# A change to a kernel

A Trainium2 kernel in raw Bass. Each change is traced through the code before it is run; then its result is given, and at the end why.

## The inputs

From the reference program:

~~~python
kernel_name = 'mk_xattn_ffn_d1_seqx_r8_41d876'
~~~

The reference program's inputs, by name, type and shape:

~~~text
x: float32 [4, 256, 256]
ctx_1024: float32 [4, 256, 128]
L0_xattn_in_proj_w: float32 [256, 128]
L0_xattn_conv_w: float32 [256, 4]
L0_xattn_conv_b: float32 [256]
L0_xattn_x_proj_w: float32 [40, 256]
L0_xattn_dt_proj_w: float32 [256, 8]
L0_xattn_dt_proj_b: float32 [256]
L0_xattn_A_log: float32 [256, 16]
L0_xattn_D: float32 [256]
L0_ffn_wg: float32 [8, 256]
L0_ffn_gate_w: float32 [8, 256, 512]
L0_ffn_up_w: float32 [8, 256, 512]
L0_ffn_down_w: float32 [8, 512, 256]
L0_ffn_shared_gate_w: float32 [256, 512]
L0_ffn_shared_up_w: float32 [256, 512]
L0_ffn_shared_down_w: float32 [512, 256]
~~~

## The kernel

This version passes the check below.

~~~python
from contextlib import ExitStack
import concourse.bass as bass
from concourse import mybir
F32 = mybir.dt.float32
F32R = mybir.dt.float32r
BF16 = mybir.dt.bfloat16
I32 = mybir.dt.int32
ALU = mybir.AluOpType
ACT = mybir.ActivationFunctionType
AX_X = mybir.AxisListType.X
P = 128
B = 4
L = 256
TL = L // P
G = 2
GB = B // G
T = GB * L
TT = T // P
DM = 128
H = 256
KH = H // P
NS = 16
DR = 8
DC = 4
I = 512
E = 8
EPS = 1e-5
IC = I // P
X = E + 1
SLOTS = X * IC
UNITS = NS * KH
PAIR = 2 * IC
MATS = 3
MAT_COLS = KH * I
GATE, UP, DOWN = range(MATS)
BC = 2 * NS
PARTS = 3
SEED = 0x5F3759DF
assert UNITS == (E // 2) * PAIR and (I // P) * H == MAT_COLS
C_IDENT = 0
C_RANK = C_IDENT + P
C_SEL = C_RANK + E
C_CONVB = C_SEL + BC
C_DTB = C_CONVB + KH
C_ALOG = C_DTB + KH
C_D = C_ALOG + KH * NS
C_INW = C_D + KH
C_XPW = C_INW + H
C_WG = C_XPW + KH * (DR + PARTS * BC)
C_TAPS = C_WG + KH * E
C_END = C_TAPS + DC * H
def build(nc, x, ctx_t, params, dt_w, weights, out):
    with ExitStack() as stack:
        def sb(name, shape, dt=F32):
            return stack.enter_context(nc.sbuf_tensor(name, shape, dt))
        def ps(name, shape):
            return stack.enter_context(nc.psum_tensor(name, shape, F32))
        def sem(name):
            return stack.enter_context(nc.semaphore(name))
        w_raw = [sb(f"w_raw{m}", [P, MAT_COLS]) for m in range(MATS)]
        w_hi = [[sb(f"w_hi{i}{m}", [P, MAT_COLS], F32R) for m in range(MATS)] for i in range(2)]
        w_lo = [[sb(f"w_lo{i}{m}", [P, MAT_COLS], F32R) for m in range(MATS)] for i in range(2)]
        par = sb("par", [P, C_END])
        dtw = sb("dtw", [DR, H])
        x_sb = sb("x_sb", [P, B, TL, H])
        ctx_sb = sb("ctx_sb", [P, B, DC - 1 + L])
        sel = sb("sel", [PARTS * BC, BC], BF16)
        convb = sb("convb", [P, KH])
        a_neg = sb("a_neg", [P, KH, NS])
        bufs = [sb(f"buf{i}", [P, KH, T]) for i in range(4)]
        conv_h, tanh_u, z, tanh_z = bufs
        step_v, step_abs, step_e, step_w = bufs[0], bufs[1], sb("step_e", [P, KH, T]), bufs[1]
        step_ln = sb("step_ln", [P, KH, T])
        rows = [sb(f"rows{g}", [PARTS * BC, T], BF16) for g in range(G)]
        row_rest = sb("row_rest", [PARTS * BC, T])
        row_mid = sb("row_mid", [PARTS * BC, T], BF16)
        dt_rows = sb("dt_rows", [DR, T])
        u = [sb(f"u{g}", [P, KH, T]) for g in range(G)]
        delta = [sb(f"delta{g}", [P, KH, T]) for g in range(G)]
        du = [sb(f"du{g}", [P, KH, T]) for g in range(G)]
        gate2 = [sb(f"gate2{g}", [P, KH, T]) for g in range(G)]
        decay = [sb(f"decay{i}", [P, GB, L]) for i in range(2)]
        drive = sb("drive", [P, T])
        state = sb("state", [P, T])
        part = [sb(f"part{i}", [P, T]) for i in range(2)]
        y_acc = sb("y_acc", [P, KH, T])
        yg = sb("yg", [P, KH, T])
        x2 = yg[:, :, :].rearrange("p k t -> p (k t)").rearrange("p (t h) -> p t h", t=TT)
        x2_s = step_ln
        x2_hi = [sb(f"x2_hi{g}", [P, KH, T], F32R) for g in range(G)]
        x2_lo = [sb(f"x2_lo{g}", [P, KH, T], F32R) for g in range(G)]
        stats = sb("stats", [P, TT, 6])
        mv = sb("mv", [P, TT, 2])
        ve = sb("ve", [P, TT])
        yi = sb("yi", [P, TT], I32)
        nr = sb("nr", [P, TT])
        logit = sb("logit", [P, TT, E])
        prob = sb("prob", [P, TT, E])
        pick = sb("pick", [P, TT, E])
        pick2 = sb("pick2", [P, TT, E])
        rest = sb("rest", [P, TT, E])
        small = sb("small", [P, 6, TT])
        wts = sb("wts", [P, TT, E])
        tanh_g = [sb(f"tanh_g{i}", [P, T]) for i in range(2)]
        gated = sb("gated", [P, T])
        hid = [sb(f"hid{i}", [P, T]) for i in range(2)]
        hid_hi = [sb(f"hid_hi{i}", [P, T], F32R) for i in range(2)]
        hid_lo = [sb(f"hid_lo{i}", [P, T], F32R) for i in range(2)]
        in_wk = sb("in_wk", [P, DC, H])
        ident = par[:, C_IDENT:C_IDENT + P]
        rank = par[:, C_RANK:C_RANK + E]
        dt_b = par[:, C_DTB:C_DTB + KH]
        d_skip = par[:, C_D:C_D + KH]
        in_w = par[:, C_INW:C_INW + H]
        xp_w = par[:, C_XPW:C_WG].rearrange("p (k c) -> p k c", k=KH)
        wg = par[:, C_WG:C_TAPS].rearrange("p (k e) -> p k e", k=KH)
        taps = par[:, C_TAPS:C_END].rearrange("p (j e) -> p j e", j=DC)
        ps_gate = [ps(f"ps_gate{i}", [P, T]) for i in range(2)]
        ps_up = [ps(f"ps_up{i}", [P, T]) for i in range(2)]
        ps_y = [ps(f"ps_y{i}", [P, TT // 2, H]) for i in range(2)]
        ps_b = ps("ps_b", [P, T])
        ps_c = ps("ps_c", [P, T])
        ps_m = [ps_b, ps_c]
        par_in, x0_in, rest_in = sem("par_in"), sem("x0_in"), sem("rest_in")
        w_in = [sem(f"w_in{m}") for m in range(MATS)]
        setup_pool, setup_exp, setup_dve = sem("setup_pool"), sem("setup_exp"), sem("setup_dve")
        conv_done = sem("conv_done")
        conv_taken = sem("conv_taken")
        u_done = sem("u_done")
        xdbl_done = sem("xdbl_done")
        dt_rows_done = sem("dt_rows_done")
        rows_hi_done = sem("rows_hi_done")
        rows_done = sem("rows_done")
        dtp_done = sem("dtp_done")
        abs_done = sem("abs_done")
        step_exp_done = sem("step_exp_done")
        step_w_done = sem("step_w_done")
        ln_done = sem("ln_done")
        delta_done = sem("delta_done")
        du_done = sem("du_done")
        z_done = sem("z_done")
        tanh_z_done = sem("tanh_z_done")
        gate2_done = sem("gate2_done")
        acc_ready = sem("acc_ready")
        yg_done = sem("yg_done")
        yt_done = sem("yt_done")
        x2_done = sem("x2_done")
        x2t_done = sem("x2t_done")
        x2_s_done = sem("x2_s_done")
        x2_hi_done = sem("x2_hi_done")
        x2_lo_done = sem("x2_lo_done")
        logits_done = sem("logits_done")
        shifted = sem("shifted")
        exp_done = sem("exp_done")
        out_stored = sem("out_stored")
        pre_link = sem("pre_link")
        post_link = sem("post_link")
        bc_done = sem("bc_done")
        decay_done = sem("decay_done")
        drive_done = sem("drive_done")
        scan_done = sem("scan_done")
        part_done = sem("part_done")
        sum_done = sem("sum_done")
        gu_done = sem("gu_done")
        tanh_done = sem("tanh_done")
        gated_done = sem("gated_done")
        hid_done = sem("hid_done")
        hid_hi_done = sem("hid_hi_done")
        hid_lo_done = sem("hid_lo_done")
        down_done = sem("down_done")
        w_hi_done = sem("w_hi_done")
        split_done = sem("split_done")
        y_taken = sem("y_taken")
        block = stack.enter_context(nc.Block())
        def split_jobs(r, last):
            at = r % IC
            if at == 0 and last < 2:
                return [(1, DOWN)]
            if at >= 2 and last < 1:
                return [(2, at - 2)]
            return []
        @block.sync
        def _(sp):
            x_tiles = x.rearrange("b (t p) h -> p b t h", p=P)
            out_tiles = out.rearrange("b (t p) h -> p b t h", p=P)
            pad = DC - 1
            sp.dma_start(par[:, :], params).then_inc(par_in, 16)
            sp.dma_start(dtw[:, :], dt_w).then_inc(par_in, 16)
            sp.dma_start(ctx_sb[:, 0:GB, pad:], ctx_t[:, 0:GB, :]).then_inc(x0_in, 16)
            sp.dma_start(x_sb[:, 0:GB].rearrange("p b t h -> p (b t) h"),
                         x_tiles[:, 0:GB].rearrange("p b t h -> p (b t) h")).then_inc(x0_in, 16)
            sp.dma_start(ctx_sb[:, GB:B, pad:], ctx_t[:, GB:B, :]).then_inc(rest_in, 16)
            sp.dma_start(x_sb[:, GB:B].rearrange("p b t h -> p (b t) h"),
                         x_tiles[:, GB:B].rearrange("p b t h -> p (b t) h")).then_inc(rest_in, 16)
            def load(n, e, m):
                sp.dma_start(w_raw[m][:, :], weights[e, m]).then_inc(w_in[m], 16)
            for m in range(MATS):
                load(0, 0, m)
            for first, end in ((1, X), (X, G * X)):
                with sp.Fori(first, end) as n:
                    for m in range(MATS):
                        sp.wait_ge(split_done, (n - 1) * MATS + m + 1)
                        load(n, n if first == 1 else n - X, m)
            for g in range(G):
                sp.wait_ge(y_taken, (g + 1) * X + 1)
                for b in range(g * GB, (g + 1) * GB):
                    sp.dma_start(out_tiles[:, b], x_sb[:, b]).then_inc(out_stored, 16)
            sp.wait_ge(out_stored, 16 * B)
        @block.tensor
        def _(pe):
            def convolve(g):
                if g > 0:
                    pe.wait_ge(conv_taken, g)
                for k in range(KH):
                    bank = ps_y[k][:, :, :].rearrange("p t h -> p (t h)")
                    for b in range(GB):
                        for j in range(DC):
                            mm = nc.tensor.matmul(bank[:, b * L:(b + 1) * L], in_wk[:, j, k * P:(k + 1) * P],
                                                  ctx_sb[:, g * GB + b, j:j + L], start=(b == 0 and j == 0),
                                                  stop=(j == DC - 1), skip_group_check=True)
                mm.then_inc(conv_done, 1)
            def x_proj(g):
                pe.wait_ge(u_done, g + 1)
                if g > 0:
                    pe.wait_ge(dt_rows_done, g)
                    pe.wait_ge(rows_done, g)
                for k in range(KH):
                    nc.tensor.matmul(ps_up[1][0:DR, :], xp_w[:, k, 0:DR], u[g][:, k, :],
                                     start=(k == 0), stop=(k == KH - 1))
                for k in range(KH):
                    mm = nc.tensor.matmul(ps_up[0][0:PARTS * BC, :], xp_w[:, k, DR:DR + PARTS * BC], u[g][:, k, :],
                                          start=(k == 0), stop=(k == KH - 1))
                mm.then_inc(xdbl_done, 1)
            def dt_proj(g):
                pe.wait_ge(dt_rows_done, g + 1)
                if g > 0:
                    pe.wait_ge(abs_done, g)
                for k in range(KH):
                    mm = nc.tensor.matmul(ps_gate[k][:, :], dtw[:, k * P:(k + 1) * P], dt_rows[:, :],
                                          start=True, stop=True)
                mm.then_inc(dtp_done, 1)
            def spread(g, n):
                pe.wait_ge(part_done, g * UNITS + n * KH + 2)
                for bank, first in ((ps_b, 0), (ps_c, NS)):
                    mm = nc.tensor.matmul(bank[:, :], sel[:, bass.ds(n + first, 1)].to_broadcast([PARTS * BC, P]),
                                          rows[g][:, :], start=True, stop=True)
                mm.then_inc(bc_done, 1)
            def transpose_y(g):
                pe.wait_ge(yg_done, g + 1)
                for b in range(GB):
                    bank = ps_m[b][:, :].rearrange("p (t h) -> p t h", t=TL)
                    for t in range(TL):
                        for k in range(KH):
                            at = b * L + t * P
                            mm = nc.tensor.transpose(bank[:, t, k * P:(k + 1) * P], yg[:, k, at:at + P], ident)
                mm.then_inc(yt_done, 1)
            def transpose_x2(g):
                pe.wait_ge(x2_done, g + 1)
                for k in range(KH):
                    for t in range(TT):
                        mm = nc.tensor.transpose(ps_m[k][:, t * P:(t + 1) * P], x2[:, t, k * P:(k + 1) * P], ident)
                mm.then_inc(x2t_done, 1)
            def logits(g):
                pe.wait_ge(x2_s_done, g + 1)
                for t in range(TT):
                    for k in range(KH):
                        mm = nc.tensor.matmul(ps_b[:, t * E:(t + 1) * E], x2_s[:, k, t * P:(t + 1) * P],
                                              wg[:, k, :], start=(t == 0 and k == 0), stop=(k == KH - 1),
                                              skip_group_check=True)
                mm.then_inc(logits_done, 1)
            def gate_up(g, p, r):
                c, at, i = g * SLOTS + p * PAIR + r, r % IC, (r // IC + g) % 2
                if at == 0:
                    pe.wait_ge(split_done, expert(g, p, r) * MATS + UP + 1)
                pe.wait_ge(hid_done, c + 1)
                for bank, m in ((ps_gate[r % 2], GATE), (ps_up[r % 2], UP)):
                    todo = [(w, act, k) for w, act in ((w_hi, x2_hi), (w_hi, x2_lo), (w_lo, x2_hi)) for k in range(KH)]
                    for n, (w, act, k) in enumerate(todo):
                        col = k * I + at * P
                        mm = nc.tensor.matmul(bank[:, :], w[i][m][:, col:col + P], act[g][:, k, :],
                                              start=(n == 0), stop=(n == len(todo) - 1))
                mm.then_inc(gu_done, 1)
            def down(g, p, r):
                c, at, i = g * SLOTS + p * PAIR + r, r % IC, (r // IC + g) % 2
                if at == 0:
                    pe.wait_ge(split_done, expert(g, p, r) * MATS + DOWN + 1)
                    pe.wait_ge(y_taken, expert(g, p, r) + 1)
                pe.wait_ge(hid_lo_done, c + 3)
                for t in range(TT):
                    for n, (h, w) in enumerate(((hid_hi, w_hi), (hid_hi, w_lo), (hid_lo, w_hi))):
                        mm = nc.tensor.matmul(ps_y[t // 2][:, t % 2, :], h[r % 2][:, t * P:(t + 1) * P],
                                              w[i][DOWN][:, at * H:(at + 1) * H],
                                              start=(at == 0 and n == 0 and t % 2 == 0),
                                              stop=(at == IC - 1 and n == 2), skip_group_check=True)
                mm.then_inc(down_done, 1)
            def expert(g, p, r):
                return g * X + p * 2 + r // IC
            def pair(g, p):
                for r in range(PAIR):
                    if g == 0 and r % KH == 0:
                        spread(1, p * (PAIR // KH) + r // KH)
                    gate_up(g, p, r + 2)
                    down(g, p, r)
            pe.wait_ge(par_in, 32)
            pe.wait_ge(x0_in, 32)
            pe.wait_ge(setup_dve, 4)
            pe.wait_ge(setup_pool, 5)
            convolve(0)
            pe.wait_ge(rest_in, 32)
            x_proj(0)
            dt_proj(0)
            convolve(1)
            x_proj(1)
            dt_proj(1)
            pe.wait_ge(rows_done, 1)
            with pe.Fori(0, NS) as n:
                spread(0, n)
            transpose_y(0)
            transpose_x2(0)
            logits(0)
            for g in range(G):
                if g == 0:
                    pe.wait_ge(delta_done, G)
                    pe.wait_ge(rows_done, G)
                    pe.wait_ge(shifted, 1)
                pe.wait_ge(x2_lo_done, g + 1)
                gate_up(g, 0, 0)
                gate_up(g, 0, 1)
                pair(g, 0)
                with pe.Fori(1, E // 2) as p:
                    pair(g, p)
                gate_up(g, E // 2, 2)
                down(g, E // 2, 0)
                if g == 0:
                    transpose_y(1)
                gate_up(g, E // 2, 3)
                for r in range(1, IC):
                    down(g, E // 2, r)
                if g == 0:
                    transpose_x2(1)
                    logits(1)
        @block.scalar
        def _(act):
            def take_conv(g):
                act.wait_ge(conv_done, g + 1)
                if g > 0:
                    act.wait_ge(delta_done, g)
                for k in range(KH):
                    bank = ps_y[k][:, :, :].rearrange("p t h -> p (t h)")
                    nc.scalar.activation(conv_h[:, k, :], bank, ACT.Identity, bias=convb[:, k:k + 1], scale=0.5)
                    ins = nc.scalar.activation(tanh_u[:, k, :], bank, ACT.Tanh, bias=convb[:, k:k + 1], scale=0.5)
                ins.then_inc(conv_taken, 1)
            def take_z(g):
                act.wait_ge(z_done, g + 1)
                nc.scalar.activation(tanh_z[:, :, :], z[:, :, :], ACT.Tanh, scale=0.5).then_inc(tanh_z_done, 1)
            def take_rows(g):
                act.wait_ge(xdbl_done, g + 1)
                nc.scalar.copy(dt_rows[:, :], ps_up[1][0:DR, :]).then_inc(dt_rows_done, 1)
                nc.scalar.copy(rows[g][:, :], ps_up[0][0:PARTS * BC, :]).then_inc(rows_hi_done, 1)
            def take_step(g):
                act.wait_ge(dtp_done, g + 1)
                act.wait_ge(u_done, g + 1)
                for k in range(KH):
                    nc.scalar.activation(step_v[:, k, :], ps_gate[k][:, :], ACT.Identity, bias=dt_b[:, k:k + 1])
                    ins = nc.scalar.activation(step_abs[:, k, :], ps_gate[k][:, :], ACT.Abs, bias=dt_b[:, k:k + 1])
                ins.then_inc(abs_done, 1)
                act.wait_ge(abs_done, g + 1)
                nc.scalar.activation(step_e[:, :, :], step_abs[:, :, :], ACT.Exp, scale=-1.0).then_inc(step_exp_done, 1)
                act.wait_ge(step_w_done, g + 1)
                nc.scalar.activation(step_ln[:, :, :], step_w[:, :, :], ACT.Ln).then_inc(ln_done, 1)
            def unit_decay(g, n, k):
                v = g * UNITS + n * KH + k
                act.wait_ge(scan_done, v + 1)
                dst = decay[k][:, :, 1:L]
                nc.scalar.activation(dst, delta[g][:, k, :].rearrange("p (b l) -> p b l", b=GB)[:, :, 1:L], ACT.Exp,
                                     scale=a_neg[:, k, bass.ds(n, 1)]).then_inc(decay_done, 1)
            def take_x2(g):
                act.wait_ge(x2t_done, g + 1)
                for k in range(KH):
                    ins = nc.scalar.copy(x2_s[:, k, :], ps_m[k][:, :])
                ins.then_inc(x2_s_done, 1)
                act.wait_ge(x2_s_done, g + 1)
                nc.scalar.copy(x2_hi[g][:, :, :], x2_s[:, :, :]).then_inc(x2_hi_done, 1)
            def router_exp(g):
                act.wait_ge(shifted, g + 1)
                nc.scalar.activation(prob[:, :, :], logit[:, :, :], ACT.Exp).then_inc(exp_done, 1)
            def split_hi(n, i, m):
                act.wait_ge(w_in[m], (n + 1) * 16)
                if not (isinstance(n, int) and n < 2):
                    if m == DOWN:
                        act.wait_ge(down_done, (n - 1) * IC + 2)
                    else:
                        act.wait_ge(gu_done, (n - 1) * IC)
                nc.scalar.copy(w_hi[i][m][:, :], w_raw[m][:, :]).then_inc(w_hi_done, 1)
            def gate_tanh(g, q, r):
                act.wait_ge(gu_done, g * SLOTS + q + 1)
                nc.scalar.activation(tanh_g[r % 2][:, :], ps_gate[r % 2][:, :], ACT.Tanh, scale=0.5).then_inc(tanh_done, 1)
            def round_hid(g, q, r):
                c = g * SLOTS + q
                act.wait_ge(hid_done, c + 3)
                act.wait_ge(down_done, c + 1)
                nc.scalar.copy(hid_hi[r % 2][:, :], hid[r % 2][:, :]).then_inc(hid_hi_done, 1)
            def slot(g, p, r, last=0, ends=False):
                if g == 0 and last == 0 and not ends:
                    unit_decay(1, p * (PAIR // KH) + r // KH, r % KH)
                if r + 1 < (IC if ends else PAIR + 1):
                    gate_tanh(g, p * PAIR + r + 1, r + 1)
                for ahead, m in split_jobs(r, last):
                    split_hi(g * X + p * 2 + r // IC + ahead, (r // IC + ahead + g) % 2, m)
                round_hid(g, p * PAIR + r, r)
            act.wait_ge(par_in, 32)
            nc.scalar.activation(a_neg[:, :, :], par[:, C_ALOG:C_D].rearrange("p (k n) -> p k n", k=KH),
                                 ACT.Exp).then_inc(setup_exp, 1)
            act.wait_ge(setup_dve, 4)
            act.wait_ge(setup_pool, 5)
            take_conv(0)
            take_z(0)
            take_rows(0)
            take_step(0)
            take_conv(1)
            take_z(1)
            take_rows(1)
            take_step(1)
            with act.Fori(0, NS) as n:
                for k in range(KH):
                    unit_decay(0, n, k)
            for n, m in ((0, GATE), (0, UP), (0, DOWN), (1, GATE), (1, UP)):
                split_hi(n, n, m)
            take_x2(0)
            router_exp(0)
            for g in range(G):
                gate_tanh(g, 0, 0)
                for r in range(PAIR):
                    slot(g, 0, r)
                full = E // 2 if g == 0 else E // 2 - 1
                with act.Fori(1, full) as p:
                    for r in range(PAIR):
                        slot(g, p, r)
                if g == 1:
                    for r in range(PAIR):
                        slot(g, full, r, last=r // IC)
                for r in range(IC):
                    slot(g, E // 2, r, last=0 if g == 0 else 2, ends=True)
                if g == 0:
                    take_x2(1)
                    router_exp(1)
        @block.gpsimd
        def _(pool):
            nc.gpsimd.memset(ctx_sb[:, :, 0:DC - 1], 0.0).then_inc(setup_pool, 1)
            for i in range(2):
                nc.gpsimd.memset(decay[i][:, :, 0:1], 0.0).then_inc(setup_pool, 1)
            pool.wait_ge(par_in, 32)
            nc.gpsimd.tensor_copy(sel[:, :], par[0:PARTS * BC, C_SEL:C_CONVB]).then_inc(setup_pool, 1)
            nc.gpsimd.tensor_tensor(in_wk[:, :, :], taps, in_w.unsqueeze(1).to_broadcast([P, DC, H]),
                                    ALU.mult).then_inc(setup_pool, 1)
            pool.sem_inc(sum_done, 2)
            pool.sem_inc(hid_lo_done, 2)
            def start_sum(g):
                if g > 0:
                    pool.wait_ge(yg_done, g)
                pool.wait_ge(u_done, g + 1)
                nc.gpsimd.tensor_tensor(y_acc[:, :, :], u[g][:, :, :], d_skip.unsqueeze(2).to_broadcast([P, KH, T]),
                                        ALU.mult).then_inc(acc_ready, 1)
                pool.wait_ge(acc_ready, g + 1)
            def add_unit(g, n, k):
                v = g * UNITS + n * KH + k
                pool.wait_ge(part_done, v + 3)
                pool.wait_ge(sum_done, v + 1)
                nc.gpsimd.tensor_tensor(y_acc[:, k, :], y_acc[:, k, :], part[k][:, :], ALU.add).then_inc(sum_done, 1)
            def split_lo(n, i, m):
                pool.wait_ge(w_hi_done, n * MATS + m + 1)
                nc.gpsimd.tensor_tensor(w_lo[i][m][:, :], w_raw[m][:, :], w_hi[i][m][:, :].bitcast(F32),
                                        ALU.subtract).then_inc(split_done, 1)
            def rest_hid(g, q, r):
                pool.wait_ge(hid_hi_done, g * SLOTS + q + 1)
                nc.gpsimd.tensor_tensor(hid_lo[r % 2][:, :], hid[r % 2][:, :], hid_hi[r % 2][:, :].bitcast(F32),
                                        ALU.subtract).then_inc(hid_lo_done, 1)
            def rest_x2(g):
                pool.wait_ge(x2_hi_done, g + 1)
                nc.gpsimd.tensor_tensor(x2_lo[g][:, :, :], x2_s[:, :, :], x2_hi[g][:, :, :].bitcast(F32),
                                        ALU.subtract).then_inc(x2_lo_done, 1)
            def slot(g, p, r, last=0, ends=False):
                for ahead, m in split_jobs(r, last):
                    split_lo(g * X + p * 2 + r // IC + ahead, (r // IC + ahead + g) % 2, m)
                rest_hid(g, p * PAIR + r, r)
                if g == 0 and not ends:
                    add_unit(1, p * (PAIR // KH) + r // KH, r % KH)
            start_sum(0)
            with pool.Fori(0, NS) as n:
                for k in range(KH):
                    add_unit(0, n, k)
            for n, m in ((0, GATE), (0, UP), (0, DOWN), (1, GATE), (1, UP)):
                split_lo(n, n, m)
            start_sum(1)
            rest_x2(0)
            for g in range(G):
                for r in range(PAIR):
                    slot(g, 0, r)
                full = E // 2 if g == 0 else E // 2 - 1
                with pool.Fori(1, full) as p:
                    for r in range(PAIR):
                        slot(g, p, r)
                if g == 1:
                    for r in range(PAIR):
                        slot(g, full, r, last=r // IC)
                for r in range(IC):
                    slot(g, E // 2, r, last=0 if g == 0 else 2, ends=True)
                if g == 0:
                    rest_x2(1)
        @block.vector
        def _(dve):
            links = {}
            def link(ins, chain):
                links[chain.name] = links.get(chain.name, 0) + 1
                ins.then_inc(chain, 1)
                dve.wait_ge(chain, links[chain.name])
            def pre(ins):
                link(ins, pre_link)
            def post(ins):
                link(ins, post_link)
            def rsqrt(step):
                y = yi[:, :].bitcast(F32)
                step(nc.vector.tensor_scalar(ve[:, :], mv[:, :, 1], EPS, None, ALU.add))
                step(nc.vector.tensor_scalar(yi[:, :], ve[:, :].bitcast(I32), 1, None, ALU.logical_shift_right))
                step(nc.vector.tensor_scalar(yi[:, :], yi[:, :], -1.0, float(SEED), ALU.mult, ALU.add))
                for _ in range(3):
                    step(nc.vector.scalar_tensor_tensor(out=nr[:, :], in0=y, scalar=-0.5, in1=y, op0=ALU.mult,
                                                        op1=ALU.mult))
                    step(nc.vector.tensor_tensor(nr[:, :], nr[:, :], ve[:, :], ALU.mult))
                    step(nc.vector.scalar_tensor_tensor(out=y, in0=nr[:, :], scalar=1.5, in1=y, op0=ALU.add,
                                                        op1=ALU.mult))
                return y
            def norm(g, step, dst):
                for t in range(TT):
                    ins = nc.vector.bn_stats(stats[:, t, :], x_sb[:, g * GB + t // TL, t % TL, :])
                step(ins)
                for t in range(TT):
                    ins = nc.vector.bn_aggr(mv[:, t, :], stats[:, t, :])
                step(ins)
                y = rsqrt(step)
                for t in range(TT):
                    ins = nc.vector.tensor_scalar(dst(t), x_sb[:, g * GB + t // TL, t % TL, :], mv[:, t, 0:1],
                                                  y[:, t:t + 1], ALU.subtract, ALU.mult)
                return ins
            def pre_norm(g):
                if g > 0:
                    dve.wait_ge(gate2_done, g)
                norm(g, pre, lambda t: z[:, t % TL, (t // TL) * L:(t // TL + 1) * L]).then_inc(z_done, 1)
            def pre_u(g):
                dve.wait_ge(conv_taken, g + 1)
                nc.vector.scalar_tensor_tensor(out=u[g][:, :, :], in0=tanh_u[:, :, :], scalar=1.0,
                                               in1=conv_h[:, :, :], op0=ALU.add, op1=ALU.mult).then_inc(u_done, 1)
            def pre_gate(g):
                dve.wait_ge(tanh_z_done, g + 1)
                nc.vector.scalar_tensor_tensor(out=gate2[g][:, :, :], in0=tanh_z[:, :, :], scalar=1.0,
                                               in1=z[:, :, :], op0=ALU.add, op1=ALU.mult).then_inc(gate2_done, 1)
            def pre_rows(g):
                a, b, c = (slice(n * BC, (n + 1) * BC) for n in range(PARTS))
                dve.wait_ge(rows_hi_done, g + 1)
                nc.vector.tensor_tensor(row_rest[c, :], ps_up[0][c, :], rows[g][c, :], ALU.subtract)
                pre(nc.vector.tensor_tensor(rows[g][b, :], ps_up[0][b, :], rows[g][b, :], ALU.subtract))
                pre(nc.vector.tensor_copy(row_mid[c, :], row_rest[c, :]))
                nc.vector.tensor_tensor(rows[g][c, :], row_rest[c, :], row_mid[c, :],
                                        ALU.subtract).then_inc(rows_done, 1)
            def pre_step(g):
                dve.wait_ge(step_exp_done, g + 1)
                nc.vector.tensor_scalar(step_w[:, :, :], step_e[:, :, :], 1.0, None, ALU.add).then_inc(step_w_done, 1)
                dve.wait_ge(step_w_done, g + 1)
                pre(nc.vector.scalar_tensor_tensor(out=step_e[:, :, :], in0=step_w[:, :, :], scalar=-1.0,
                                                   in1=step_e[:, :, :], op0=ALU.add, op1=ALU.subtract))
                dve.wait_ge(ln_done, g + 1)
                pre(nc.vector.tensor_tensor(step_e[:, :, :], step_ln[:, :, :], step_e[:, :, :], ALU.subtract))
                nc.vector.scalar_tensor_tensor(out=delta[g][:, :, :], in0=step_v[:, :, :], scalar=0.0,
                                               in1=step_e[:, :, :], op0=ALU.max, op1=ALU.add).then_inc(delta_done, 1)
                dve.wait_ge(delta_done, g + 1)
                nc.vector.tensor_tensor(du[g][:, :, :], delta[g][:, :, :], u[g][:, :, :], ALU.mult).then_inc(du_done, 1)
            def unit_drive(g, n, k):
                dve.wait_ge(bc_done, g * NS + n + 1)
                dve.wait_ge(scan_done, g * UNITS + n * KH + k + 2)
                nc.vector.tensor_tensor(drive[:, :], du[g][:, k, :], ps_b[:, :], ALU.mult).then_inc(drive_done, 1)
            def unit_scan(g, n, k):
                v = g * UNITS + n * KH + k
                dve.wait_ge(drive_done, v + 1)
                dve.wait_ge(decay_done, v + 1)
                nc.vector.tensor_tensor_scan(state[:, :], decay[k][:, :, :].rearrange("p b l -> p (b l)"), drive[:, :],
                                             0.0, ALU.mult, ALU.add).then_inc(scan_done, 1)
            def unit_part(g, n, k):
                v = g * UNITS + n * KH + k
                dve.wait_ge(scan_done, v + 3)
                dve.wait_ge(sum_done, v + 1)
                nc.vector.tensor_tensor(part[k][:, :], state[:, :], ps_c[:, :], ALU.mult).then_inc(part_done, 1)
            def post_gate(g):
                dve.wait_ge(sum_done, (g + 1) * UNITS + 2)
                nc.vector.scalar_tensor_tensor(out=yg[:, :, :], in0=y_acc[:, :, :], scalar=0.5, in1=gate2[g][:, :, :],
                                               op0=ALU.mult, op1=ALU.mult).then_inc(yg_done, 1)
            def post_norm(g):
                dve.wait_ge(yt_done, g + 1)
                for b in range(GB):
                    xb = x_sb[:, g * GB + b].rearrange("p t h -> p (t h)")
                    ins = nc.vector.tensor_tensor(xb, xb, ps_m[b][:, :], ALU.add)
                post(ins)
                norm(g, post, lambda t: x2[:, t, :]).then_inc(x2_done, 1)
            def route(g):
                def wide(ap):
                    return ap.unsqueeze(2).to_broadcast([P, TT, E])
                ranks = rank.unsqueeze(1).to_broadcast([P, TT, E])
                top, total, first, second, mark, share = (small[:, n, :] for n in range(6))
                dve.wait_ge(logits_done, g + 1)
                lg = ps_b[:, 0:TT * E].rearrange("p (t e) -> p t e", t=TT)
                post(nc.vector.tensor_reduce(top, lg, AX_X, ALU.max))
                nc.vector.tensor_tensor(logit[:, :, :], lg, wide(top), ALU.subtract).then_inc(shifted, 1)
                dve.wait_ge(exp_done, g + 1)
                post(nc.vector.tensor_reduce(total, prob[:, :, :], AX_X, ALU.add))
                post(nc.vector.reciprocal(total, total))
                post(nc.vector.tensor_tensor(prob[:, :, :], prob[:, :, :], wide(total), ALU.mult))
                post(nc.vector.tensor_reduce(first, prob[:, :, :], AX_X, ALU.max))
                post(nc.vector.tensor_tensor(pick[:, :, :], prob[:, :, :], wide(first), ALU.is_equal))
                post(nc.vector.tensor_tensor(pick[:, :, :], pick[:, :, :], ranks, ALU.mult))
                post(nc.vector.tensor_reduce(mark, pick[:, :, :], AX_X, ALU.max))
                post(nc.vector.tensor_tensor(pick[:, :, :], ranks, wide(mark), ALU.is_equal))
                post(nc.vector.scalar_tensor_tensor(out=rest[:, :, :], in0=pick[:, :, :], scalar=-2.0,
                                                    in1=prob[:, :, :], op0=ALU.mult, op1=ALU.add))
                post(nc.vector.tensor_reduce(second, rest[:, :, :], AX_X, ALU.max))
                post(nc.vector.tensor_tensor(pick2[:, :, :], rest[:, :, :], wide(second), ALU.is_equal))
                post(nc.vector.tensor_tensor(pick2[:, :, :], pick2[:, :, :], ranks, ALU.mult))
                post(nc.vector.tensor_reduce(mark, pick2[:, :, :], AX_X, ALU.max))
                post(nc.vector.tensor_tensor(pick2[:, :, :], ranks, wide(mark), ALU.is_equal))
                post(nc.vector.tensor_tensor(share, first, second, ALU.add))
                post(nc.vector.tensor_scalar(share, share, 2.0, None, ALU.mult))
                post(nc.vector.reciprocal(share, share))
                post(nc.vector.tensor_tensor(pick[:, :, :], pick[:, :, :], pick2[:, :, :], ALU.add))
                post(nc.vector.tensor_tensor(pick[:, :, :], pick[:, :, :], prob[:, :, :], ALU.mult))
                post(nc.vector.tensor_tensor(wts[:, :, :], pick[:, :, :], wide(share), ALU.mult))
            def gate_mul(g, q, r):
                dve.wait_ge(tanh_done, g * SLOTS + q + 1)
                dve.wait_ge(hid_done, g * SLOTS + q + 2)
                nc.vector.scalar_tensor_tensor(out=gated[:, :], in0=tanh_g[r % 2][:, :], scalar=1.0,
                                               in1=ps_gate[r % 2][:, :], op0=ALU.add, op1=ALU.mult).then_inc(gated_done, 1)
            def up_mul(g, q, r):
                dve.wait_ge(gated_done, g * SLOTS + q + 1)
                dve.wait_ge(hid_lo_done, g * SLOTS + q + 1)
                nc.vector.tensor_tensor(hid[r % 2][:, :], gated[:, :], ps_up[r % 2][:, :], ALU.mult).then_inc(hid_done, 1)
            def add_expert(g, e):
                dve.wait_ge(down_done, g * SLOTS + e * IC + IC + 2)
                for t in range(TT):
                    weight = 0.5 if isinstance(e, int) and e == E else wts[:, t, bass.ds(e, 1)]
                    xt = x_sb[:, g * GB + t // TL, t % TL, :]
                    ins = nc.vector.scalar_tensor_tensor(out=xt, in0=ps_y[t // 2][:, t % 2, :], scalar=weight,
                                                         in1=xt, op0=ALU.mult, op1=ALU.add)
                ins.then_inc(y_taken, 1)
            def slot(g, p, r, ends=False):
                unit = (1, p * (PAIR // KH) + r // KH, r % KH) if g == 0 and not ends else None
                gate_mul(g, p * PAIR + r, r)
                if unit:
                    unit_drive(*unit)
                up_mul(g, p * PAIR + r, r)
                if r % IC == 0 and not (isinstance(p, int) and p == 0 and r == 0):
                    add_expert(g, p * 2 + r // IC - 1)
                if unit:
                    unit_scan(*unit)
                    unit_part(*unit)
            dve.wait_ge(par_in, 32)
            nc.vector.tensor_scalar(convb[:, :], par[:, C_CONVB:C_DTB], 0.5, None, ALU.mult).then_inc(setup_dve, 1)
            dve.wait_ge(setup_exp, 1)
            nc.vector.tensor_scalar(a_neg[:, :, :], a_neg[:, :, :], -1.0, None, ALU.mult).then_inc(setup_dve, 1)
            for s, n in ((hid_done, 2), (down_done, 2), (scan_done, 2), (part_done, 2), (y_taken, 1), (setup_dve, 2)):
                dve.sem_inc(s, n)
            dve.wait_ge(x0_in, 32)
            pre_norm(0)
            pre_u(0)
            pre_gate(0)
            pre_rows(0)
            dve.wait_ge(rest_in, 32)
            pre_norm(1)
            pre_step(0)
            pre_u(1)
            pre_gate(1)
            pre_rows(1)
            pre_step(1)
            with dve.Fori(0, NS) as n:
                for k in range(KH):
                    unit_drive(0, n, k)
                    unit_scan(0, n, k)
                    unit_part(0, n, k)
            post_gate(0)
            post_norm(0)
            route(0)
            for g in range(G):
                for r in range(PAIR):
                    slot(g, 0, r)
                with dve.Fori(1, E // 2) as p:
                    for r in range(PAIR):
                        slot(g, p, r)
                for r in range(IC):
                    slot(g, E // 2, r, ends=True)
                    if g == 0 and r == 0:
                        post_gate(1)
                if g == 0:
                    post_norm(1)
                add_expert(g, E)
                if g == 0:
                    route(1)
def kernel(x, ctx_1024, L0_xattn_in_proj_w, L0_xattn_conv_w, L0_xattn_conv_b, L0_xattn_x_proj_w,
           L0_xattn_dt_proj_w, L0_xattn_dt_proj_b, L0_xattn_A_log, L0_xattn_D, L0_ffn_wg, L0_ffn_gate_w,
           L0_ffn_up_w, L0_ffn_down_w, L0_ffn_shared_gate_w, L0_ffn_shared_up_w, L0_ffn_shared_down_w):
    import numpy as np
    import concourse.bacc as bacc
    from concourse.bass_utils import run_bass_kernel_spmd
    def halves(a):
        a = np.asarray(a).reshape(-1, P, int(np.prod(np.shape(a)[1:], dtype=int)))
        return a.transpose(1, 0, 2).reshape(P, -1)
    xp = np.asarray(L0_xattn_x_proj_w).T
    xp = np.concatenate([xp[:, :DR]] + [xp[:, DR:]] * PARTS, axis=1)
    sel = np.zeros((P, BC), np.float32)
    sel[:PARTS * BC] = np.tile(np.eye(BC, dtype=np.float32), (PARTS, 1))
    params = np.concatenate([
        np.eye(P, dtype=np.float32),
        np.tile(np.arange(E, 0, -1, dtype=np.float32), (P, 1)), sel,
        halves(L0_xattn_conv_b), halves(L0_xattn_dt_proj_b), halves(L0_xattn_A_log),
        halves(L0_xattn_D), np.asarray(L0_xattn_in_proj_w).T, halves(xp),
        halves(np.asarray(L0_ffn_wg).T),
        np.tile(np.asarray(L0_xattn_conv_w).T.reshape(1, -1), (P, 1))], axis=1)
    gate = np.concatenate([np.asarray(L0_ffn_gate_w), np.asarray(L0_ffn_shared_gate_w)[None]])
    up = np.concatenate([np.asarray(L0_ffn_up_w), np.asarray(L0_ffn_shared_up_w)[None]])
    down = np.concatenate([np.asarray(L0_ffn_down_w), np.asarray(L0_ffn_shared_down_w)[None]])
    weights = np.stack([np.stack([halves(gate[e]), halves(up[e]), halves(down[e])]) for e in range(X)])
    arrays = {
        "x": np.ascontiguousarray(x),
        "ctx_t": np.ascontiguousarray(np.asarray(ctx_1024).transpose(2, 0, 1)),
        "params": np.ascontiguousarray(params),
        "dt_w": np.ascontiguousarray(np.asarray(L0_xattn_dt_proj_w).T),
        "weights": np.ascontiguousarray(weights),
    }
    nc = bacc.Bacc("TRN2", target_bir_lowering=False, num_devices=1)
    args = [nc.dram_tensor(name, a.shape, mybir.dt.from_np(a.dtype), kind="ExternalInput").ap()
            for name, a in arrays.items()]
    args.append(nc.dram_tensor("out", (B, L, H), F32, kind="ExternalOutput").ap())
    build(nc, *args)
    result = run_bass_kernel_spmd(nc, [arrays], core_ids=[0])
    return result.results[0]["out"]
~~~

## The check

Each version is built for the chip and then run in the instruction-level simulator with its race detector on. The run must end, and the outputs must be finite and agree with the reference within bounds. A version can fail by a data race, a semaphore race, a deadlock, NaN or inf, wrong values, a read of memory that it has not written, or a refusal by the build. The simulator fills memory that was never written with NaN and refuses most reads of bytes that still belong to an earlier tile.

## Change 1, to the kernel above

~~~diff
--- before.py
+++ after.py
@@ -36,6 +36,7 @@
 BC = 2 * NS
 PARTS = 3
 SEED = 0x5F3759DF
+CUTS = (2, 6, 10)
 assert UNITS == (E // 2) * PAIR and (I // P) * H == MAT_COLS
 C_IDENT = 0
 C_RANK = C_IDENT + P
@@ -80,8 +81,8 @@
         du = [sb(f"du{g}", [P, KH, T]) for g in range(G)]
         gate2 = [sb(f"gate2{g}", [P, KH, T]) for g in range(G)]
         decay = [sb(f"decay{i}", [P, GB, L]) for i in range(2)]
-        drive = sb("drive", [P, T])
-        state = sb("state", [P, T])
+        drive = [sb(f"drive{i}", [P, T]) for i in range(KH)]
+        state = [sb(f"state{i}", [P, T]) for i in range(KH)]
         part = [sb(f"part{i}", [P, T]) for i in range(2)]
         y_acc = sb("y_acc", [P, KH, T])
         yg = sb("yg", [P, KH, T])
@@ -155,7 +156,8 @@
         out_stored = sem("out_stored")
         pre_link = sem("pre_link")
         post_link = sem("post_link")
-        bc_done = sem("bc_done")
+        b_done = sem("b_done")
+        c_done = sem("c_done")
         decay_done = sem("decay_done")
         drive_done = sem("drive_done")
         scan_done = sem("scan_done")
@@ -172,13 +174,13 @@
         split_done = sem("split_done")
         y_taken = sem("y_taken")
         block = stack.enter_context(nc.Block())
-        def split_jobs(r, last):
+        def split_job(r, last):
             at = r % IC
-            if at == 0 and last < 2:
-                return [(1, DOWN)]
-            if at >= 2 and last < 1:
-                return [(2, at - 2)]
-            return []
+            if at == IC - 1 and last < 1:
+                return 2, GATE
+            if at < 2 and last < 2:
+                return 1, UP + at
+            return None
         @block.sync
         def _(sp):
             x_tiles = x.rearrange("b (t p) h -> p b t h", p=P)
@@ -240,11 +242,14 @@
                                           start=True, stop=True)
                 mm.then_inc(dtp_done, 1)
             def spread(g, n):
-                pe.wait_ge(part_done, g * UNITS + n * KH + 2)
-                for bank, first in ((ps_b, 0), (ps_c, NS)):
-                    mm = nc.tensor.matmul(bank[:, :], sel[:, bass.ds(n + first, 1)].to_broadcast([PARTS * BC, P]),
-                                          rows[g][:, :], start=True, stop=True)
-                mm.then_inc(bc_done, 1)
+                v = g * UNITS + n * KH
+                for bank, first, used, done in ((ps_b, 0, drive_done, b_done), (ps_c, NS, part_done, c_done)):
+                    pe.wait_ge(used, v + 2)
+                    nc.tensor.matmul(bank[:, :], sel[:, bass.ds(n + first, 1)].to_broadcast([PARTS * BC, P]),
+                                     rows[g][:, :], start=True, stop=True).then_inc(done, 1)
+            def spreads(g, first, end):
+                with pe.Fori(first, end) as n:
+                    spread(g, n)
             def transpose_y(g):
                 pe.wait_ge(yg_done, g + 1)
                 for b in range(GB):
@@ -310,11 +315,12 @@
             x_proj(0)
             dt_proj(0)
             convolve(1)
+            pe.wait_ge(rows_done, 1)
+            spreads(0, 0, CUTS[0])
             x_proj(1)
+            spreads(0, CUTS[0], CUTS[1])
             dt_proj(1)
-            pe.wait_ge(rows_done, 1)
-            with pe.Fori(0, NS) as n:
-                spread(0, n)
+            spreads(0, CUTS[1], NS)
             transpose_y(0)
             transpose_x2(0)
             logits(0)
@@ -374,6 +380,10 @@
                 dst = decay[k][:, :, 1:L]
                 nc.scalar.activation(dst, delta[g][:, k, :].rearrange("p (b l) -> p b l", b=GB)[:, :, 1:L], ACT.Exp,
                                      scale=a_neg[:, k, bass.ds(n, 1)]).then_inc(decay_done, 1)
+            def decays(g, first, end):
+                with act.Fori(first, end) as n:
+                    for k in range(KH):
+                        unit_decay(g, n, k)
             def take_x2(g):
                 act.wait_ge(x2t_done, g + 1)
                 for k in range(KH):
@@ -401,13 +411,13 @@
                 act.wait_ge(down_done, c + 1)
                 nc.scalar.copy(hid_hi[r % 2][:, :], hid[r % 2][:, :]).then_inc(hid_hi_done, 1)
             def slot(g, p, r, last=0, ends=False):
-                if g == 0 and last == 0 and not ends:
+                gate_tanh(g, p * PAIR + r, r)
+                if g == 0 and not ends:
                     unit_decay(1, p * (PAIR // KH) + r // KH, r % KH)
-                if r + 1 < (IC if ends else PAIR + 1):
-                    gate_tanh(g, p * PAIR + r + 1, r + 1)
-                for ahead, m in split_jobs(r, last):
+                round_hid(g, p * PAIR + r, r)
+                if split_job(r, last):
+                    ahead, m = split_job(r, last)
                     split_hi(g * X + p * 2 + r // IC + ahead, (r // IC + ahead + g) % 2, m)
-                round_hid(g, p * PAIR + r, r)
             act.wait_ge(par_in, 32)
             nc.scalar.activation(a_neg[:, :, :], par[:, C_ALOG:C_D].rearrange("p (k n) -> p k n", k=KH),
                                  ACT.Exp).then_inc(setup_exp, 1)
@@ -417,19 +427,19 @@
             take_z(0)
             take_rows(0)
             take_step(0)
+            decays(0, 0, CUTS[0])
             take_conv(1)
             take_z(1)
+            for n, m in ((0, GATE), (0, UP), (0, DOWN), (1, GATE)):
+                split_hi(n, n, m)
+            decays(0, CUTS[0], CUTS[1])
             take_rows(1)
+            decays(0, CUTS[1], CUTS[2])
             take_step(1)
-            with act.Fori(0, NS) as n:
-                for k in range(KH):
-                    unit_decay(0, n, k)
-            for n, m in ((0, GATE), (0, UP), (0, DOWN), (1, GATE), (1, UP)):
-                split_hi(n, n, m)
+            decays(0, CUTS[2], NS)
             take_x2(0)
             router_exp(0)
             for g in range(G):
-                gate_tanh(g, 0, 0)
                 for r in range(PAIR):
                     slot(g, 0, r)
                 full = E // 2 if g == 0 else E // 2 - 1
@@ -467,6 +477,10 @@
                 pool.wait_ge(part_done, v + 3)
                 pool.wait_ge(sum_done, v + 1)
                 nc.gpsimd.tensor_tensor(y_acc[:, k, :], y_acc[:, k, :], part[k][:, :], ALU.add).then_inc(sum_done, 1)
+            def sums(g, first, end):
+                with pool.Fori(first, end) as n:
+                    for k in range(KH):
+                        add_unit(g, n, k)
             def split_lo(n, i, m):
                 pool.wait_ge(w_hi_done, n * MATS + m + 1)
                 nc.gpsimd.tensor_tensor(w_lo[i][m][:, :], w_raw[m][:, :], w_hi[i][m][:, :].bitcast(F32),
@@ -480,17 +494,17 @@
                 nc.gpsimd.tensor_tensor(x2_lo[g][:, :, :], x2_s[:, :, :], x2_hi[g][:, :, :].bitcast(F32),
                                         ALU.subtract).then_inc(x2_lo_done, 1)
             def slot(g, p, r, last=0, ends=False):
-                for ahead, m in split_jobs(r, last):
+                rest_hid(g, p * PAIR + r, r)
+                if split_job(r, last):
+                    ahead, m = split_job(r, last)
                     split_lo(g * X + p * 2 + r // IC + ahead, (r // IC + ahead + g) % 2, m)
-                rest_hid(g, p * PAIR + r, r)
                 if g == 0 and not ends:
                     add_unit(1, p * (PAIR // KH) + r // KH, r % KH)
             start_sum(0)
-            with pool.Fori(0, NS) as n:
-                for k in range(KH):
-                    add_unit(0, n, k)
-            for n, m in ((0, GATE), (0, UP), (0, DOWN), (1, GATE), (1, UP)):
+            sums(0, 0, CUTS[1])
+            for n, m in ((0, GATE), (0, UP), (0, DOWN), (1, GATE)):
                 split_lo(n, n, m)
+            sums(0, CUTS[1], NS)
             start_sum(1)
             rest_x2(0)
             for g in range(G):
@@ -575,20 +589,28 @@
                 dve.wait_ge(delta_done, g + 1)
                 nc.vector.tensor_tensor(du[g][:, :, :], delta[g][:, :, :], u[g][:, :, :], ALU.mult).then_inc(du_done, 1)
             def unit_drive(g, n, k):
-                dve.wait_ge(bc_done, g * NS + n + 1)
-                dve.wait_ge(scan_done, g * UNITS + n * KH + k + 2)
-                nc.vector.tensor_tensor(drive[:, :], du[g][:, k, :], ps_b[:, :], ALU.mult).then_inc(drive_done, 1)
+                v = g * UNITS + n * KH + k
+                dve.wait_ge(b_done, g * NS + n + 1)
+                dve.wait_ge(scan_done, v + 1)
+                nc.vector.tensor_tensor(drive[k][:, :], du[g][:, k, :], ps_b[:, :], ALU.mult).then_inc(drive_done, 1)
             def unit_scan(g, n, k):
                 v = g * UNITS + n * KH + k
-                dve.wait_ge(drive_done, v + 1)
+                dve.wait_ge(drive_done, v + 3)
                 dve.wait_ge(decay_done, v + 1)
-                nc.vector.tensor_tensor_scan(state[:, :], decay[k][:, :, :].rearrange("p b l -> p (b l)"), drive[:, :],
-                                             0.0, ALU.mult, ALU.add).then_inc(scan_done, 1)
+                dve.wait_ge(part_done, v + 1)
+                nc.vector.tensor_tensor_scan(state[k][:, :], decay[k][:, :, :].rearrange("p b l -> p (b l)"),
+                                             drive[k][:, :], 0.0, ALU.mult, ALU.add).then_inc(scan_done, 1)
             def unit_part(g, n, k):
                 v = g * UNITS + n * KH + k
+                dve.wait_ge(c_done, g * NS + n + 1)
                 dve.wait_ge(scan_done, v + 3)
                 dve.wait_ge(sum_done, v + 1)
-                nc.vector.tensor_tensor(part[k][:, :], state[:, :], ps_c[:, :], ALU.mult).then_inc(part_done, 1)
+                nc.vector.tensor_tensor(part[k][:, :], state[k][:, :], ps_c[:, :], ALU.mult).then_inc(part_done, 1)
+            def units(g, first, end):
+                with dve.Fori(first, end) as n:
+                    for step in (unit_drive, unit_scan, unit_part):
+                        for k in range(KH):
+                            step(g, n, k)
             def post_gate(g):
                 dve.wait_ge(sum_done, (g + 1) * UNITS + 2)
                 nc.vector.scalar_tensor_tensor(out=yg[:, :, :], in0=y_acc[:, :, :], scalar=0.5, in1=gate2[g][:, :, :],
@@ -651,37 +673,35 @@
             def slot(g, p, r, ends=False):
                 unit = (1, p * (PAIR // KH) + r // KH, r % KH) if g == 0 and not ends else None
                 gate_mul(g, p * PAIR + r, r)
+                up_mul(g, p * PAIR + r, r)
+                if r % IC == 1 and not (isinstance(p, int) and p == 0 and r == 1):
+                    add_expert(g, p * 2 + r // IC - 1)
                 if unit:
                     unit_drive(*unit)
-                up_mul(g, p * PAIR + r, r)
-                if r % IC == 0 and not (isinstance(p, int) and p == 0 and r == 0):
-                    add_expert(g, p * 2 + r // IC - 1)
-                if unit:
                     unit_scan(*unit)
                     unit_part(*unit)
             dve.wait_ge(par_in, 32)
             nc.vector.tensor_scalar(convb[:, :], par[:, C_CONVB:C_DTB], 0.5, None, ALU.mult).then_inc(setup_dve, 1)
             dve.wait_ge(setup_exp, 1)
             nc.vector.tensor_scalar(a_neg[:, :, :], a_neg[:, :, :], -1.0, None, ALU.mult).then_inc(setup_dve, 1)
-            for s, n in ((hid_done, 2), (down_done, 2), (scan_done, 2), (part_done, 2), (y_taken, 1), (setup_dve, 2)):
+            for s, n in ((hid_done, 2), (drive_done, 2), (down_done, 2), (scan_done, 2), (part_done, 2), (y_taken, 1), (setup_dve, 2)):
                 dve.sem_inc(s, n)
             dve.wait_ge(x0_in, 32)
             pre_norm(0)
             pre_u(0)
             pre_gate(0)
-            pre_rows(0)
             dve.wait_ge(rest_in, 32)
             pre_norm(1)
+            pre_rows(0)
             pre_step(0)
+            units(0, 0, CUTS[0])
             pre_u(1)
             pre_gate(1)
+            units(0, CUTS[0], CUTS[1])
             pre_rows(1)
+            units(0, CUTS[1], CUTS[2])
             pre_step(1)
-            with dve.Fori(0, NS) as n:
-                for k in range(KH):
-                    unit_drive(0, n, k)
-                    unit_scan(0, n, k)
-                    unit_part(0, n, k)
+            units(0, CUTS[2], NS)
             post_gate(0)
             post_norm(0)
             route(0)
~~~

### Trace

1. The diff, hunk by hunk.
- `CUTS = (2, 6, 10)`: trip bounds for split loops.
- `drive`, `state`: one [P, T] buffer each becomes one per k.
- `bc_done` becomes `b_done` and `c_done`.
- `split_jobs` becomes `split_job`: at 0 gives (1, UP), at 1 (1, DOWN), at 3 (2, GATE).
- PE: `spread` waits per bank on `drive_done` or `part_done`; the group 0 spreads are cut around `x_proj(1)` and `dt_proj(1)`.
- ACT: `decays` is cut at 2, 6 and 10 around `take_conv(1)`, `take_rows(1)` and `take_step(1)`; the early splits move; `slot` is reordered.
- Pool: `sums` is cut at 6; `slot` is reordered.
- DVE: `unit_*` use per-k buffers, `units` runs both drives, both scans, both parts; `add_expert` moves to r % IC == 1; `drive_done` is seeded with 2; `pre_rows(0)` moves; units are interleaved with group 1 setup.

2. Does SBUF still hold it? Weights take 61440 bytes per partition, `par` 1710*4 = 6840, `dtw` 1024, `x_sb` 8192, `ctx_sb` 4144, and `sel`, `convb`, `a_neg` 200: 81840. `bufs`, `step_e`, `step_ln` add 24576 (106416). `rows`, `row_rest`, `row_mid`, `dt_rows` add 7168 (113584). `u`, `delta`, `du`, `gate2` add 32768 (146352). `decay` 4096, `drive` 4096, `state` 4096, `part` 4096, `y_acc` and `yg` 8192 reach 170928. `x2_hi` and `x2_lo` add 16384 (187312); the router tiles 1040 (188352); FFN tiles 18432 (206784); `in_wk` 4096: 210880. The Trainium skill's SBUF page gives about 208 KiB usable, 212992 bytes. About 2 KB remain.

3. Banks and the spread. With n=0, `pe.wait_ge(used, v + 2)` is met by the seeds. With n=1, v=2: `drive_done` >= 4 means drives 0 and 1 have read `ps_b`, and `part_done` >= 4 means parts 0 and 1 have read `ps_c`. For g=1, n=0 the value is 34, all 32 group 0 units plus the seed. `logits(0)` results in `ps_b` are covered by `pe.wait_ge(shifted, 1)`. This closes.

4. Per-k buffers. `unit_drive` for v=2 waits `scan_done` >= 3, seed 2 plus scan 0, the last reader of `drive[0]`. `unit_scan` waits `drive_done` >= v + 3, its own drive, and `part_done` >= v + 1, so for v=2 part 0 has read `state[0]`. `unit_part` waits `c_done`, its own scan, and `sum_done` >= v + 1 for `part[k]`. Last unit of group 1, v=63: `drive_done` >= 66 = 2 + 64. Both orders (units and slot) satisfy these.

5. Split order. The preamble gives (0,G),(0,U),(0,D),(1,G); slots give (1,U),(1,D),(2,G),(2,U), in rising `n * MATS + m`, which the counts need. In g=1 the `full` pair yields (7,U),(7,D),(8,G), then with last=1 (8,U),(8,D); the shared expert has last=2 and none. Slot 1 of expert e waits `down_done` >= 4e + 2, which `round_hid` already required. This closes.

6. Can the later `add_expert` stall PE? `down(8)` waits `y_taken` >= 3, supplied in DVE slot 9 after its two multiplies. Those need `gate_up(9)`, issued before `down(7)`, and `hid_lo_done` >= 10, satisfied by rest_hid 0 to 7. ACT slot 8 needs `down_done` >= 9, downs 0 to 6. No cycle.

7. ACT's early decays: who writes `delta[0]` before `decays(0, 0, CUTS[0])`? `unit_decay` has one wait, `act.wait_ge(scan_done, v + 1)`. DVE seeds `scan_done` with 2 at setup, so v=0 (needs 1) and v=1 (needs 2) pass with no scan done. They read `delta[g][:, k, :]`.
The writer is DVE `pre_step(0)`: `dve.wait_ge(ln_done, g + 1)`, one subtract into `step_e` with its link, then `out=delta[g][:, :, :] ... .then_inc(delta_done, 1)`.
ACT in `take_step(0)` ends with the Ln that increments `ln_done`, and its next instruction is the Exp of unit 0.

8. Does another wait order them? In the passing code ACT passed `act.wait_ge(delta_done, g)` with g=1 inside `take_conv(1)` before any decay. The new sequence is `take_step(0)`, `decays(0, 0, CUTS[0])`, `take_conv(1)`, so the wait now follows the first four decays. ACT's last synchronisation with DVE is `step_w_done` >= 1, incremented before the delta instruction. The `Fori` is on ACT alone and no printed line there adds a wait on DVE. Nothing orders the read with the write.

9. Timing on this schedule. Using the ScalarE page's rate, an Exp over 510 elements takes about 0.6 to 0.7 us and follows Ln on ACT. DVE must still do a 1024-element fp32 subtract, over 1 us by the VectorE page, before the delta write starts. So unit 0 likely reads bytes never written, which hold NaN. Unit 2 waits `scan_done` >= 3, and scan 0 comes after delta on DVE, so only units 0 and 1 are exposed.

10. The remaining interleaving. `take_conv(1)` still waits `delta_done` >= 1 before overwriting `step_v` and `step_w`. `pre_norm(1)` waits `gate2_done` >= 1 for `z`. `take_rows(1)` waits `xdbl_done` >= 2, behind `dt_proj(0)` on PE, before overwriting `dt_rows`. `x_proj(1)` waits `rows_done` >= 1 for `ps_up[0]`, and `units(0, 0, CUTS[0])` on DVE meets `spreads(0, 0, CUTS[0])` on PE. Pool reaches `split_lo` after six n, with w_hi independent of it. No cycle appears.

11. Weighing. One fault stands: ACT reads `delta[0]` for units 0 and 1 with no wait on `delta_done`, against the DVE write of the same bytes. The pair is unordered on every schedule, so the race detector should report it. The same read also takes in NaN, so a NaN or unwritten-read report could come first. The forecast is a data race on `delta[0]`, with those two as the nearest alternatives.

Verdict before the run: it fails with a data race (chance of passing: 3 in 100).

### Result

The version read memory that it had not written, or went out of bounds.

~~~text
RuntimeError: Attempt to read data for sbuf tensor delta0 (id: 41) accessed memory that's uninitialized
~~~

## Trying a fix

Steps 7 to 9 found it: `delta0` is `delta[0]`, read by ACT units 0 and 1 before `delta_done` reaches 1. The same slip is `du[0]`, read without `du_done`. Separately, `split_hi(1, GATE)` waits through SP on Pool's split, which waits on ACT's later decays: a deadlock.

~~~diff
--- before.py
+++ after.py
@@ -428,4 +428,5 @@
             take_rows(0)
             take_step(0)
+            act.wait_ge(delta_done, 1)
             decays(0, 0, CUTS[0])
             take_conv(1)
@@ -502,8 +503,8 @@
                     add_unit(1, p * (PAIR // KH) + r // KH, r % KH)
             start_sum(0)
-            sums(0, 0, CUTS[1])
+            sums(0, 0, CUTS[0])
             for n, m in ((0, GATE), (0, UP), (0, DOWN), (1, GATE)):
                 split_lo(n, n, m)
-            sums(0, CUTS[1], NS)
+            sums(0, CUTS[0], NS)
             start_sum(1)
             rest_x2(0)
@@ -589,4 +590,5 @@
                 dve.wait_ge(delta_done, g + 1)
                 nc.vector.tensor_tensor(du[g][:, :, :], delta[g][:, :, :], u[g][:, :, :], ALU.mult).then_inc(du_done, 1)
+                dve.wait_ge(du_done, g + 1)
             def unit_drive(g, n, k):
                 v = g * UNITS + n * KH + k
~~~

The two waits order `delta[0]` and `du[0]` before their first readers; DVE reaches both increments without ACT's decays. Pool now splits after units 0 to 3, whose decays precede ACT's splits, so `split_done` reaches 1 and SP can load expert 1's gate. The two `sums` ranges still cover all 16 values of n, and no buffer grows. The remaining risk is another missing order in the interleaved setup, which the first failure hid; the recounted waits show none. Chance of passing: 88 in 100.

The patched version passed the check.

The run confirms that the unwritten read is gone and the program ends with right values. Neither the deadlock nor the `du[0]` read was seen in a run, and no hunk was tested alone. The patch cures the fault, though not run on a chip. In it Pool's adds from unit 4 on follow its four splits, so `unit_part` of unit 6 waits for them. The `delta_done` wait could also stand in `decays`.

## Why change 1 failed

The rule, from the code: a wait that a seed already meets shows that a buffer is free and does not prove that the input was written. The passing kernel ran `take_conv(1)`, with `act.wait_ge(delta_done, g)`, before any decay. A chip could be harmed: the Trainium skill's overview page says engines run independently, ordered only by semaphores, so the Exp could take old bytes.

The trace in hindsight. Steps 7 to 9 found the read, and step 9 even said it comes before the write on this schedule. Step 11 then put the race first; a read that the trace itself expects before the first write should have ranked as an unwritten read above a race report.

Step 10 is false: "w_hi independent of it. No cycle appears". ACT's split of (1, GATE) waits `w_in[GATE]` >= 32; that load waits `split_done` >= 1; Pool's first `split_lo` follows `sums(0, 0, CUTS[1])`, whose last unit, v=11, needs `part_done` >= 14, hence decays that ACT issues only after that split. This closes a cycle (not run).

Step 4 checked `drive` and `state` but not `du`. `unit_drive` reads `du[g]` right after `pre_step(0)` with no wait on `du_done`, and the Trainium skill's VectorE page says the pipeline drain between two instructions does not make such a read safe (not run); the patched version adds the wait. So "One fault stands" in step 11 is wrong too.

To carry over. When work moves ahead of a stage that carried a wait, list every input of the moved loop and find what orders its write before the read, be it a wait of its own or a chain through others, discounting waits that a seed already meets. When loops are cut around other jobs on several engines, follow one load's chain through every engine for a cycle.
